# A change to a kernel

A Trainium2 kernel in Tile for eight cores. Each change is traced through the code before it is run; then its result is given, and at the end why.

## The inputs

From the reference program:

~~~python
kernel_name = 'mk_prb_d1_jaxref_r4_628b53'
~~~

The reference program's inputs, by name, type and shape, before any split over the cores:

~~~text
L0_attn_x: bfloat16 [4, 1024, 512]
L0_attn_Wq: bfloat16 [512, 512]
L0_attn_bq: bfloat16 [512]
L0_attn_Wk: bfloat16 [512, 512]
L0_attn_bk: bfloat16 [512]
L0_attn_Wv: bfloat16 [512, 512]
L0_attn_bv: bfloat16 [512]
L0_attn_Wo: bfloat16 [512, 512]
L0_attn_bo: bfloat16 [512]
L0_ffn_gate_w: bfloat16 [8, 512]
L0_ffn_w1: bfloat16 [8, 704, 512]
L0_ffn_w2: bfloat16 [8, 512, 352]
~~~

## The kernel

This version passes the check below.

~~~python
import contextlib
import numpy as np
import ml_dtypes
import concourse.bass as bass
from concourse import mybir
from concourse.libnrt import PhysicalAddress
from concourse.masks import make_identity
from concourse.replica_groups import get_dma_mask_from_physical, logical_to_physical_core_id
BF = mybir.dt.bfloat16
F32 = mybir.dt.float32
I32 = mybir.dt.int32
U32 = mybir.dt.uint32
I16 = mybir.dt.int16
AF = mybir.ActivationFunctionType
ALU = mybir.AluOpType
AX = mybir.AxisListType
CAP = 176
NS = 8 * CAP
SCALE = 1.0 / np.sqrt(32.0)
def input_shard_spec():
    return {
        "L0_attn_x": (("core_a", "core_b"), None, None),
        "L0_attn_Wq": ("hbm", None),
        "L0_attn_Wk": ("hbm", None),
        "L0_attn_Wv": ("hbm", None),
        "L0_attn_bq": ("hbm",),
        "L0_attn_bk": ("hbm",),
        "L0_attn_bv": ("hbm",),
    }
def _tables():
    bf = ml_dtypes.bfloat16
    pos = np.arange(1024)
    cq = np.zeros((128, 1024), np.float32)
    ck = np.zeros((128, 1024), np.float32)
    sel = np.zeros((2, 128, 9, 32), np.float32)
    cq[24] = 1.0
    ck[0] = (pos // 128) * 128
    ck[1] = pos % 128
    ck[2] = 1.0
    for j, src in enumerate([0, 1, 0, 1, 2, 2, 2, 2, 2, 2]):
        sel[:, src, 8, j] = 1.0
    for r in range(16):
        cq[25 + r] = np.where(r > pos // 64, -128.0, 0.0)
        ck[3 + r] = (pos // 64 == r) * 1.0
        sel[:, 25 + r, 0:8, 10 + r] = 1.0
        sel[:, 3 + r, 8, 10 + r] = 1.0
    for h in range(8):
        s = 2.0 ** (-0.5 * (h + 1))
        rem = -(s * pos.astype(np.float64))
        for j in range(3):
            piece = rem.astype(np.float32).astype(bf)
            cq[3 * h + j] = piece.astype(np.float32)
            rem = rem - piece.astype(np.float64)
        sh = np.float32(s).astype(bf).astype(np.float64)
        sl = np.float32(s - sh).astype(bf).astype(np.float64)
        for hf in range(2):
            f = 2.0 ** (-4 * hf)
            sel[hf, 24, h, 0:2] = sh * f
            sel[hf, 24, h, 2:4] = sl * f
            for j in range(3):
                sel[hf, 3 * h + j, h, 4 + j] = f
    return cq.astype(bf), ck.astype(bf), sel.reshape(2, 128, 288).astype(bf)
def _target(arm, r):
    rank = arm.logical % 8
    phys = logical_to_physical_core_id(arm.logical - rank + r)
    pa = PhysicalAddress.from_phys(phys)
    mask = get_dma_mask_from_physical(arm.pa.phys, phys)
    return dict(pid=pa.pnc, routing_id=pa.rid, dma_engine_mask=mask), bin(mask).count("1")
def kernel(tc, ins, outs):
    nc = tc.nc
    out = outs[0]
    x = ins["L0_attn_x"][0]
    w1 = ins["L0_ffn_w1"]
    w2 = ins["L0_ffn_w2"]
    cq_np, ck_np, sel_np = _tables()
    cq_d = nc.inline_tensor(cq_np, name="tab_cq")
    ck_d = nc.inline_tensor(ck_np, name="tab_ck")
    sel_d = nc.inline_tensor(sel_np, name="tab_sel")
    par_np = np.zeros((128, 4), np.float32)
    odd = (np.arange(128) // 32) % 2
    for ab in range(2):
        par_np[:, ab] = odd == ab
        par_np[:, 2 + ab] = np.where(odd == ab, SCALE, 1.0)
    par_d = nc.inline_tensor(par_np, name="tab_par")
    pid = nc.partition_id()
    hf = pid % 2
    fh = (pid + 1) % 2
    with (
        tc.sbuf_pool(name="cst", bufs=1) as cst,
        tc.sbuf_pool(name="wk2", bufs=2) as wk2,
        tc.sbuf_pool(name="wk4", bufs=4) as wk4,
        tc.psum_pool(name="psS", bufs=2) as psS,
        tc.psum_pool(name="psO", bufs=2) as psO,
        tc.psum_pool(name="psM", bufs=2) as psM,
        tc.tile_pool(name="dr", bufs=1, space=bass.MemoryType.DRAM) as dr,
        contextlib.ExitStack() as ctx,
    ):
        elym = tc.sbuf_pool(name="ely", bufs=1)
        ely = elym.__enter__()
        gw = ely.tile([8, 512], BF, name="gw")
        nc.scalar.dma_start(out=gw[:], in_=ins["L0_ffn_gate_w"][:, :])
        xa = ely.tile([128, 8, 512], BF, name="xa")
        xv = x.rearrange("(i h p) e -> p h i e", h=2, p=128)
        nc.sync.dma_start(out=xa[:, 0:4].unsqueeze(1), in_=xv[:, bass.ds(hf, 1)])
        nc.sync.dma_start(out=xa[:, 4:8].unsqueeze(1), in_=xv[:, bass.ds(fh, 1)])
        wT = {}
        for nm in ("Wk", "Wq", "Wv"):
            t = ely.tile([128, 4, 256], BF, name=f"{nm}T")
            nc.sync.dma_start_transpose(out=t[:], in_=ins[f"L0_attn_{nm}"][:, :])
            wT[nm] = t
        par = cst.tile([128, 4], F32, name="par")
        nc.scalar.dma_start(out=par[:], in_=par_d[:, :])
        ck = ely.tile([128, 1024], BF, name="ck")
        cq = ely.tile([128, 1024], BF, name="cq")
        sel = ely.tile([128, 288], BF, name="sel")
        nc.scalar.dma_start(out=sel[:].unsqueeze(1), in_=sel_d.rearrange("h p c -> p h c")[:, bass.ds(hf, 1)])
        nc.scalar.dma_start(out=ck[:], in_=ck_d[:, :])
        nc.scalar.dma_start(out=cq[:], in_=cq_d[:, :])
        bqk = ely.tile([128, 2, 2], BF, name="bqk")
        for w, nm in enumerate(("bq", "bk")):
            nc.gpsimd.dma_start(out=bqk[:, w, :], in_=ins[f"L0_attn_{nm}"].rearrange("(g p) -> p g", p=128))
        bvb = ely.tile([128, 256], BF, name="bvb")
        nc.gpsimd.dma_start(out=bvb[:], in_=ins["L0_attn_bv"].rearrange("(o d) -> o d", o=1).broadcast_to([128, 256]))
        bob = ely.tile([128, 512], BF, name="bob")
        nc.gpsimd.dma_start(out=bob[:], in_=ins["L0_attn_bo"].rearrange("(o d) -> o d", o=1).broadcast_to([128, 512]))
        zt = ely.tile([128, 512], BF, name="zt")
        nc.gpsimd.memset(zt[:], 0.0)
        xe_d = dr.tile([3 * NS, 512], BF, name="xe_d")
        y_d = dr.tile([3 * NS, 512], BF, name="y_d")
        nc.scalar.dma_start(out=xe_d[0:NS, :].rearrange("(p r) e -> p r e", p=128), in_=zt[:].unsqueeze(1).to_broadcast([128, 11, 512]))
        idt = cst.tile([128, 128], BF, name="idt")
        make_identity(nc, idt[:])
        onesb = ely.tile([128, 128], BF, name="onesb")
        nc.vector.memset(onesb[:], 1.0)
        ltri = ely.tile([128, 128], BF, name="ltri")
        cmask = cst.tile([128, 128], BF, name="cmask")
        nc.gpsimd.affine_select(out=ltri[:], in_=onesb[:], pattern=[[1, 128]], compare_op=ALU.is_gt, fill=0.0, base=0, channel_multiplier=-1)
        nc.gpsimd.affine_select(out=cmask[:], in_=onesb[:], pattern=[[1, 128]], compare_op=ALU.is_ge, fill=0.0, base=0, channel_multiplier=-1)
        iota8 = cst.tile([128, 8], F32, name="iota8")
        nc.gpsimd.iota(iota8[:], pattern=[[1, 8]], base=0, channel_multiplier=0, allow_small_or_imprecise_dtypes=True)
        epst = cst.tile([128, 1], F32, name="epst")
        nc.vector.memset(epst[:], 1e-5)
        V = cst.tile([128, 8, 8, 64], BF, name="V")
        nc.gpsimd.memset(V[:, :, :, 32:64], 0.0)
        nc.gpsimd.memset(V[:, :, :, 32:33], 1.0)
        gsum = ely.tile([8, 1], F32, name="gsum")
        nc.vector.reduce_sum(gsum[:], gw[:], axis=AX.X)
        gc = ely.tile([8, 512], F32, name="gc")
        nc.vector.tensor_scalar(out=gsum[:], in0=gsum[:], scalar1=1.0 / 512, scalar2=None, op0=ALU.mult)
        nc.vector.tensor_scalar(out=gc[:], in0=gw[:], scalar1=gsum[:], scalar2=None, op0=ALU.subtract)
        ghl = ely.tile([8, 2, 512], BF, name="ghl")
        nc.vector.tensor_copy(ghl[:, 0, :], gc[:])
        nc.vector.tensor_tensor(ghl[:, 1, :], gc[:], ghl[:, 0, :], op=ALU.subtract)
        gps = psM.tile([128, 4, 2, 8], BF, name="gps", tag="M")
        for k in range(4):
            for v in range(2):
                nc.tensor.transpose(gps[:, k, v, :], ghl[:, v, 128 * k : 128 * k + 128], idt[0:8, 0:8])
        gT = ely.tile([128, 4, 16], BF, name="gT")
        nc.vector.tensor_copy(gT[:], gps[:].rearrange("p k v e -> p k (v e)"))
        xoT = ely.tile([128, 4, 512], BF, name="xoT")
        for t in range(4):
            tp = psM.tile([128, 4, 128], BF, name="tp", tag="M")
            for k in range(4):
                nc.tensor.transpose(tp[:, k, :], xa[:, t, 128 * k : 128 * k + 128], idt[:])
            nc.scalar.copy(xoT[:, :, 128 * t : 128 * t + 128], tp[:])
        lps = psM.tile([128, 4, 16], F32, name="lps", tag="M")
        for t in range(4):
            for k in range(4):
                nc.tensor.matmul(lps[:, t, :], lhsT=xoT[:, k, 128 * t : 128 * t + 128], rhs=gT[:, k, :], start=k == 0, stop=k == 3)
        st = ely.tile([128, 8, 6], F32, name="st")
        mv = ely.tile([128, 8, 2], F32, name="mv")
        rstd = cst.tile([128, 8], F32, name="rstd")
        xn = cst.tile([128, 8, 512], BF, name="xn")
        def stats(hh):
            for t in range(4 * hh, 4 * hh + 4):
                nc.vector.bn_stats(st[:, t, :], xa[:, t, :])
                nc.vector.bn_aggr(mv[:, t, :], st[:, t, :])
            sl = slice(4 * hh, 4 * hh + 4)
            nc.scalar.activation(rstd[:, sl], mv[:, sl, 1], AF.Sqrt, bias=epst[:], scale=1.0)
        def norm(hh):
            sl = slice(4 * hh, 4 * hh + 4)
            nc.vector.reciprocal(rstd[:, sl], rstd[:, sl])
            for t in range(4 * hh, 4 * hh + 4):
                nc.vector.tensor_scalar(out=xn[:, t, :], in0=xa[:, t, :], scalar1=mv[:, t, 0:1], scalar2=rstd[:, t : t + 1], op0=ALU.subtract, op1=ALU.mult)
        stats(0)
        norm(0)
        lg2 = ely.tile([128, 4, 16], F32, name="lg2")
        nc.vector.tensor_copy(lg2[:], lps[:])
        lg = ely.tile([128, 4, 8], F32, name="lg")
        nc.vector.tensor_tensor(lg[:], lg2[:, :, 0:8], lg2[:, :, 8:16], op=ALU.add)
        mx = cst.tile([128, 4, 8], F32, name="mx")
        mi = ely.tile([128, 4, 8], U32, name="mi")
        for t in range(4):
            nc.vector.max_with_indices(mx[:, t, :], mi[:, t, :], lg[:, t, :])
        ef = ely.tile([128, 4, 2], F32, name="ef")
        nc.vector.tensor_copy(ef[:], mi[:, :, 0:2])
        msk = ely.tile([128, 2, 4, 8], F32, name="msk")
        for j in range(2):
            nc.vector.tensor_tensor(msk[:, j], iota8[:].unsqueeze(1).to_broadcast([128, 4, 8]), ef[:, :, j : j + 1].to_broadcast([128, 4, 8]), op=ALU.is_equal)
        mb = ely.tile([128, 4, 8], BF, name="mb")
        nc.vector.tensor_tensor(mb[:], msk[:, 0], msk[:, 1], op=ALU.add)
        pps = psM.tile([128, 4, 8], F32, name="pps", tag="M")
        for t in range(4):
            for s in range(t):
                nc.tensor.matmul(pps[:, t, :], lhsT=onesb[:], rhs=mb[:, s, :], start=s == 0, stop=False)
            nc.tensor.matmul(pps[:, t, :], lhsT=ltri[:], rhs=mb[:, t, :], start=t == 0, stop=True)
        pos = ely.tile([128, 2, 4, 8], F32, name="pos")
        for j in range(2):
            nc.vector.tensor_tensor(pos[:, j], msk[:, j], pps[:], op=ALU.mult)
        pj = ely.tile([128, 2, 4], F32, name="pj")
        nc.vector.reduce_sum(pj[:], pos[:], axis=AX.X)
        ov = ely.tile([128, 2, 4], F32, name="ov")
        row = ely.tile([128, 2, 4], F32, name="row")
        nc.vector.scalar_tensor_tensor(out=row[:], in0=ef[:].rearrange("p t j -> p j t"), scalar=float(CAP), in1=pj[:], op0=ALU.mult, op1=ALU.add)
        for c in (CAP, 2 * CAP):
            nc.vector.tensor_scalar(out=ov[:], in0=pj[:], scalar1=float(c), scalar2=float(NS - CAP), op0=ALU.is_ge, op1=ALU.mult)
            nc.vector.tensor_tensor(row[:], row[:], ov[:], op=ALU.add)
        rowi = cst.tile([128, 2, 4], I32, name="rowi")
        nc.vector.tensor_copy(rowi[:], row[:])
        scat = []
        for t in range(4):
            for j in range(2):
                si = nc.gpsimd.indirect_dma_start(out=xe_d[:], out_offset=bass.IndirectOffsetOnAxis(ap=rowi[:, j, t : t + 1], axis=0), in_=xn[:, t, :], in_offset=None)
                for p_ in scat:
                    tc.declare_no_dep(si.ins, p_.ins, reason="slot rows are distinct")
                scat.append(si)
        stats(1)
        norm(1)
        xnT = [cst.tile([128, 4, 2, 2, 128], BF, name=f"xnT{c}") for c in range(2)]
        for t in (0, 1, 4, 5, 2, 3, 6, 7):
            i, own = t % 4, t < 4
            tp = psM.tile([128, 4, 128], BF, name="tp", tag="M")
            for k in range(4):
                nc.tensor.transpose(tp[:, k, :], xn[:, t, 128 * k : 128 * k + 128], idt[:])
            nc.vector.tensor_copy(xnT[i // 2][:, :, i % 2, bass.ds(hf if own else fh, 1), :], tp[:].unsqueeze(2))
        w1T = [None] * 8
        w2T = [None] * 8
        xeT = [None] * 8
        def load_expert(e):
            a = cst.tile([128, 4, 704], BF, name=f"w1T{e}")
            nc.sync.dma_start_transpose(out=a[:], in_=w1[e])
            b = cst.tile([128, 3, 512], BF, name=f"w2T{e}")
            nc.sync.dma_start_transpose(out=b[:, 0:2, :], in_=w2[e][:, 0:256])
            nc.sync.dma_start_transpose(out=b[:, 2:3, :], in_=w2[e][:, 224:352])
            nc.gpsimd.memset(b[0:32, 2, :], 0.0)
            w1T[e], w2T[e] = a, b
        def load_xe(e):
            a = cst.tile([128, 4, CAP], BF, name=f"xeT{e}")
            nc.sync.dma_start_transpose(out=a[:], in_=xe_d[CAP * e : CAP * e + CAP, :])
            xeT[e] = a
        for e in range(5):
            load_expert(e)
        for e in range(5):
            load_xe(e)
        for e in range(5, 8):
            load_expert(e)
            load_xe(e)
        WoT = cst.tile([128, 4, 512], BF, name="WoT")
        nc.sync.dma_start_transpose(out=WoT[:], in_=ins["L0_attn_Wo"][:, :])
        bqkf = ely.tile([128, 2, 2, 2], F32, name="bqkf")
        for w in range(2):
            for ab in range(2):
                pc = 2 + ab if w == 0 else ab
                nc.vector.tensor_scalar(out=bqkf[:, w, ab, :], in0=bqk[:, w, :], scalar1=par[:, pc : pc + 1], scalar2=par[:, ab : ab + 1], op0=ALU.mult, op1=ALU.mult)
        QT = cst.tile([128, 2, 2, 1024], BF, name="QT")
        KT = cst.tile([128, 2, 2, 1024], BF, name="KT")
        for half in range(2):
            cs = slice(512 * half, 512 * half + 512)
            xh = xnT[half][:].rearrange("p k i h c -> p k (i h c)")
            for nm, dst, ctab in (("Wk", KT, ck), ("Wq", QT, cq)):
                for g in range(2):
                    ps = psS.tile([128, 2, 512], F32, name="pqk", tag="S")
                    for k in range(4):
                        for j in range(4):
                            nc.tensor.matmul(ps[32 * j : 32 * j + 32, j % 2, :], lhsT=wT[nm][:, k, 128 * g + 32 * j : 128 * g + 32 * j + 32], rhs=xh[:, k, :], start=k == 0, stop=k == 3, tile_position=(0, 32 * j))
                    for j in range(4):
                        ar = 32 * (j ^ 1)
                        hsel = 4 * g + j if nm == "Wq" else 8
                        nc.tensor.matmul(ps[ar : ar + 32, j % 2, :], lhsT=sel[:, 32 * hsel : 32 * hsel + 32], rhs=ctab[:, cs], start=True, stop=True, tile_position=(0, ar))
                    for ab in range(2):
                        if nm == "Wq":
                            nc.scalar.activation(dst[:, g, ab, cs], ps[:, ab, :], AF.Identity, bias=bqkf[:, 0, ab, g : g + 1], scale=par[:, 2 + ab : 3 + ab])
                        else:
                            nc.vector.tensor_scalar(out=dst[:, g, ab, cs], in0=ps[:, ab, :], scalar1=bqkf[:, 1, ab, g : g + 1], scalar2=None, op0=ALU.add)
        for t in range(8):
            ps = psM.tile([128, 256], F32, name="pv", tag="M")
            xh = xnT[t // 4][:].rearrange("p k i h c -> p k (i h c)")
            for k in range(4):
                nc.tensor.matmul(ps[:], lhsT=xh[:, k, 128 * (t % 4) : 128 * (t % 4) + 128], rhs=wT["Wv"][:, k, :], start=k == 0, stop=k == 3)
            nc.vector.tensor_tensor(V[:, t, :, 0:32], ps[:].rearrange("p (h d) -> p h d", h=8), bvb[:].rearrange("p (h d) -> p h d", h=8), op=ALU.add)
        xb = cst.tile([128, 4, 512], F32, name="xb")
        nc.gpsimd.tensor_tensor(xb[:], xa[:, 0:4], bob[:].unsqueeze(1).to_broadcast([128, 4, 512]), op=ALU.add)
        wts = cst.tile([128, 2, 4], F32, name="wts")
        ee = cst.tile([128, 4], F32, name="ee")
        nc.vector.tensor_tensor(ee[:], mx[:, :, 1], mx[:, :, 0], op=ALU.subtract)
        nc.vector.tensor_tensor(ee[:], ee[:], rstd[:, 0:4], op=ALU.mult)
        nc.scalar.activation(ee[:], ee[:], AF.Exp)
        nc.vector.tensor_scalar(out=wts[:, 0], in0=ee[:], scalar1=1.0, scalar2=2.0, op0=ALU.add, op1=ALU.mult)
        nc.vector.reciprocal(wts[:, 0], wts[:, 0])
        nc.vector.tensor_tensor(wts[:, 1], wts[:, 0], ee[:], op=ALU.mult)
        elym.__exit__(None, None, None)
        late = ctx.enter_context(tc.sbuf_pool(name="late", bufs=1))
        Ox = late.tile([128, 4, 2, 256], BF, name="Ox")
        res = late.tile([128, 4, 512], BF, name="res")
        fin = late.tile([128, 4, 8, 512], BF, name="fin")
        O2 = cst.tile([128, 4, 2, 256], BF, name="O2")
        hbuf = {}
        def expert_chunk(e, c):
            if c == 0:
                hbuf[e] = wk2.tile([128, 3, CAP], BF, name="h")
            h = hbuf[e]
            if c < 3:
                c0 = (0, 128, 224)[c]
                gu = psM.tile([128, 2, CAP], F32, name="gu", tag="M")
                for v in range(2):
                    for k in range(4):
                        nc.tensor.matmul(gu[:, v, :], lhsT=w1T[e][:, k, 352 * v + c0 : 352 * v + c0 + 128], rhs=xeT[e][:, k, :], start=k == 0, stop=k == 3)
                th = wk4.tile([128, CAP], BF, name="th")
                nc.scalar.activation(th[:], gu[:, 0, :], AF.Tanh, scale=0.5)
                ga = wk4.tile([128, CAP], BF, name="ga")
                nc.vector.scalar_tensor_tensor(out=ga[:], in0=th[:], scalar=1.0, in1=gu[:, 0, :], op0=ALU.add, op1=ALU.mult)
                nc.vector.tensor_tensor(h[:, c, :], ga[:], gu[:, 1, :], op=ALU.mult)
                return
            for q in range(2):
                yp = psM.tile([88, 512], F32, name="yp", tag="M")
                for m in range(3):
                    nc.tensor.matmul(yp[:], lhsT=h[:, m, 88 * q : 88 * q + 88], rhs=w2T[e][:, m, :], start=m == 0, stop=m == 2)
                ys = wk4.tile([88, 512], BF, name="ys", tag="row")
                if q == 0:
                    nc.vector.tensor_copy(ys[:], yp[:])
                else:
                    nc.scalar.copy(ys[:], yp[:])
                nc.sync.dma_start(out=y_d[CAP * e + 88 * q : CAP * e + 88 * q + 88, :], in_=ys[:])
        pts, ops_, obs = {}, {}, {}
        def emit_s(u):
            i, hp, m = u
            g, ab = hp // 2, hp % 2
            diag = m == i
            w = 384 if diag else 512
            sp = psS.tile([128, 2, 512], F32, name="sp", tag="S")
            for kk in range(2):
                kt = 2 * m + kk
                q0 = 256 * i + (128 if diag and kk else 0)
                nq = 256 * (i + 1) - q0
                for j in range(2):
                    rows = slice(64 * j, 64 * j + 64)
                    nc.tensor.matmul(sp[:, j, 256 * kk : 256 * kk + nq], lhsT=KT[rows, g, ab, 128 * kt : 128 * kt + 128], rhs=QT[rows, g, ab, q0 : q0 + nq], start=True, stop=True)
            pt = wk4.tile([128, 2, 512], BF, name="pt")
            nc.scalar.activation(pt[:, :, 0:w], sp[:, :, 0:w], AF.Exp)
            if diag:
                mk = cmask[:].unsqueeze(1).to_broadcast([128, 2, 128])
                for c in (0, 256):
                    nc.vector.tensor_tensor(pt[:, :, c : c + 128], pt[:, :, c : c + 128], mk, op=ALU.mult)
            pts[u] = pt
        def emit_pv(u):
            i, hp, m = u
            g, ab = hp // 2, hp % 2
            diag = m == i
            pt = pts.pop(u)
            if m == 0:
                ops_[i, hp] = psO.tile([128, 512], F32, name="op", tag="O")
            op = ops_[i, hp]
            for kk in range(2):
                for j in range(2):
                    hl = 4 * g + 2 * j + ab
                    q0 = 128 if diag and kk else 0
                    nc.tensor.matmul(op[64 * j : 64 * j + 64, q0:256], lhsT=V[:, 2 * m + kk, hl, :], rhs=pt[:, j, 256 * kk : 256 * kk + 256 - q0], start=m == 0 and kk == 0, stop=diag and kk == 1, tile_position=(0, 64 * j), skip_group_check=True)
            if diag:
                ob = wk4.tile([128, 256], BF, name="ob")
                nc.vector.tensor_copy(ob[:], op[:, 0:256])
                obs[i, hp] = ob
        def finish(i, hp):
            g, ab = hp // 2, hp % 2
            ob = obs.pop((i, hp))
            tp = psM.tile([128, 2, 2, 64], BF, name="tpo", tag="M")
            for qq in range(2):
                nc.tensor.transpose(tp[:, qq].rearrange("p j d -> p (j d)"), ob[:, 128 * qq : 128 * qq + 128], idt[:])
            rc = wk4.tile([128, 2, 2, 1], F32, name="rc")
            nc.vector.reciprocal(rc[:], tp[:, :, :, 32:33])
            ov_ = O2[:, i].rearrange("p q (g j a d) -> p q g j a d", g=2, j=2, a=2)[:, :, g, :, ab, :]
            nc.vector.tensor_tensor(ov_, tp[:, :, :, 0:32], rc[:].to_broadcast([128, 2, 2, 32]), op=ALU.mult)
        def combine(cc_unused=None):
            for t in (3, 2, 1, 0):
                for j in range(2):
                    yg = wk4.tile([128, 512], BF, name="yg", tag="row")
                    nc.gpsimd.indirect_dma_start(out=yg[:], out_offset=None, in_=y_d[:], in_offset=bass.IndirectOffsetOnAxis(ap=rowi[:, j, t : t + 1], axis=0))
                    nc.vector.scalar_tensor_tensor(out=xb[:, t, :], in0=yg[:], scalar=wts[:, j, t : t + 1], in1=xb[:, t, :], op0=ALU.mult, op1=ALU.add)
        with tc.collective(replica_groups=[list(range(8))], shared_outs=[Ox[:], fin[:]], sems=8) as cc:
            def exchange(i):
                for arm in tc.SwitchCoreId([mybir.EngineType.Pool], n=128):
                    rank = arm.logical % 8
                    h = rank % 2
                    for dst, qq in ((rank ^ 1, 1 - h), (rank, h)):
                        kw, n = _target(arm, dst)
                        cc.remote_dma(Ox[:, i, h, :], O2[:, i, qq, :], remote_sem=cc.sems[i], **kw)
            def project(i):
                cc.wait_inc(cc.sems[i], 32, acquire=[Ox[:, i]])
                tp = psM.tile([128, 4, 128], BF, name="tp", tag="M")
                for k in range(4):
                    nc.tensor.transpose(tp[:, k, :], Ox[:, i, k // 2, 128 * (k % 2) : 128 * (k % 2) + 128], idt[:])
                oT = wk2.tile([128, 4, 128], BF, name="oT")
                nc.vector.tensor_copy(oT[:], tp[:])
                wp = psM.tile([128, 512], F32, name="wp", tag="M")
                for k in range(4):
                    nc.tensor.matmul(wp[:], lhsT=oT[:, k, :], rhs=WoT[:, k, :], start=k == 0, stop=k == 3)
                nc.vector.tensor_tensor(res[:, i, :], wp[:], xb[:, i, :], op=ALU.add)
                for arm in tc.SwitchCoreId([mybir.EngineType.Pool], n=128):
                    rank = arm.logical % 8
                    kw, n = _target(arm, 0)
                    cc.remote_dma(fin[:, i, rank, :], res[:, i, :], remote_sem=cc.sems[4 + i], **kw)
            def store(i):
                for arm in tc.SwitchCoreId([mybir.EngineType.Pool], n=128):
                    rank = arm.logical % 8
                    if rank == 0:
                        tot = sum(bin(get_dma_mask_from_physical(logical_to_physical_core_id(arm.logical + r), arm.pa.phys)).count("1") for r in range(8))
                        cc.wait_inc(cc.sems[4 + i], tot, acquire=[fin[:, i]])
                        for h in range(2):
                            ov_ = out.rearrange("b (i h p) e -> p i h b e", i=4, h=2)[:, i, h]
                            nc.gpsimd.dma_start(out=ov_, in_=fin[:, i].rearrange("p (b h) e -> p h b e", h=2)[:, h])
            units = [(i, hp, m) for i in (3, 2, 1, 0) for hp in range(4) for m in range(i + 1)]
            pairs = [units[2 * n : 2 * n + 2] for n in range(20)]
            chunks = [(e, c) for e in range(8) for c in range(4)]
            FIRST, PER = 4, 3
            todo = []
            for u in pairs[0]:
                emit_s(u)
            combined = False
            for n in range(20):
                ch = []
                if n >= FIRST:
                    for _ in range(PER):
                        if chunks:
                            ch.append(chunks.pop(0))
                for c in ch[:1]:
                    expert_chunk(*c)
                for u in pairs[n]:
                    emit_pv(u)
                if n + 1 < 20:
                    for u in pairs[n + 1]:
                        emit_s(u)
                for c in ch[1:]:
                    expert_chunk(*c)
                for u in pairs[n]:
                    if u[2] == u[0]:
                        finish(u[0], u[1])
                        if u[1] == 3:
                            exchange(u[0])
                            todo.append(u[0])
                if not chunks and not combined:
                    combine()
                    combined = True
                elif combined and todo and n < 19:
                    project(todo[0])
                    todo.pop(0)
            for i in todo:
                project(i)
            for i in (3, 2, 1, 0):
                store(i)
~~~

## The check

Each version is built for the chip and then run in the instruction-level simulator with its race detector on. The run must end, and the outputs must be finite and agree with the reference within bounds. A version can fail by a data race, a semaphore race, a deadlock, NaN or inf, wrong values, a read of memory that it has not written, or a refusal by the build. The simulator fills memory that was never written with NaN and refuses most reads of bytes that still belong to an earlier tile. Tile gives a tile its slot at its first write; tiles of one tag take their slots in the order in which the code first writes them, while other ready work may be reordered; a deadlock over slots is found when the kernel is built. The race detector takes semaphore waits and drains, with what follows from them, as order. Queue order serves between TensorE's matmuls and transposes, except in the row-tile case below; on another engine it does not order a compute instruction's write after an earlier compute instruction's read, whatever the distance. It also counts as data races, when nothing orders them, two engines on one PSUM bank and 32-partition quadrant, reads included; two matmuls from different row tiles of one tiling mode into one bank and quadrant; and two Pool instructions in which different Q7 cores both read or both write the same 16 partitions, the cores being counted from each operand's start partition. A wait on an engine's compute instruction covers its earlier compute instructions. Most reads of SBUF or PSUM bytes last written under another tensor's name are refused, padding included.

## Change 1, to the kernel above

~~~diff
--- before.py
+++ after.py
@@ -143,6 +143,8 @@
         V = cst.tile([128, 8, 8, 64], BF, name="V")
         nc.gpsimd.memset(V[:, :, :, 32:64], 0.0)
         nc.gpsimd.memset(V[:, :, :, 32:33], 1.0)
+        xb = cst.tile([128, 4, 512], F32, name="xb")
+        nc.gpsimd.tensor_tensor(xb[:], xa[:, 0:4], bob[:].unsqueeze(1).to_broadcast([128, 4, 512]), op=ALU.add)
         gsum = ely.tile([8, 1], F32, name="gsum")
         nc.vector.reduce_sum(gsum[:], gw[:], axis=AX.X)
         gc = ely.tile([8, 512], F32, name="gc")
@@ -241,8 +243,14 @@
             nc.sync.dma_start_transpose(out=a[:], in_=w1[e])
             b = cst.tile([128, 3, 512], BF, name=f"w2T{e}")
             nc.sync.dma_start_transpose(out=b[:, 0:2, :], in_=w2[e][:, 0:256])
-            nc.sync.dma_start_transpose(out=b[:, 2:3, :], in_=w2[e][:, 224:352])
-            nc.gpsimd.memset(b[0:32, 2, :], 0.0)
+            if e < 7:
+                o = e * 512 * 352 + 256
+                v = w2.rearrange("e h i -> (e h i)")[o : o + 512 * 352].rearrange("(h i) -> h i", i=352)[:, 0:128]
+            else:
+                v = w2[e][:, 224:352]
+            nc.sync.dma_start_transpose(out=b[:, 2:3, :], in_=v)
+            if e == 7:
+                nc.gpsimd.memset(b[0:32, 2, :], 0.0)
             w1T[e], w2T[e] = a, b
         def load_xe(e):
             a = cst.tile([128, 4, CAP], BF, name=f"xeT{e}")
@@ -257,6 +265,14 @@
             load_xe(e)
         WoT = cst.tile([128, 4, 512], BF, name="WoT")
         nc.sync.dma_start_transpose(out=WoT[:], in_=ins["L0_attn_Wo"][:, :])
+        wts = cst.tile([128, 2, 4], F32, name="wts")
+        ee = cst.tile([128, 4], F32, name="ee")
+        nc.vector.tensor_tensor(ee[:], mx[:, :, 1], mx[:, :, 0], op=ALU.subtract)
+        nc.vector.tensor_tensor(ee[:], ee[:], rstd[:, 0:4], op=ALU.mult)
+        nc.scalar.activation(ee[:], ee[:], AF.Exp)
+        nc.vector.tensor_scalar(out=wts[:, 0], in0=ee[:], scalar1=1.0, scalar2=2.0, op0=ALU.add, op1=ALU.mult)
+        nc.vector.reciprocal(wts[:, 0], wts[:, 0])
+        nc.vector.tensor_tensor(wts[:, 1], wts[:, 0], ee[:], op=ALU.mult)
         bqkf = ely.tile([128, 2, 2, 2], F32, name="bqkf")
         for w in range(2):
             for ab in range(2):
@@ -288,113 +304,109 @@
             for k in range(4):
                 nc.tensor.matmul(ps[:], lhsT=xh[:, k, 128 * (t % 4) : 128 * (t % 4) + 128], rhs=wT["Wv"][:, k, :], start=k == 0, stop=k == 3)
             nc.vector.tensor_tensor(V[:, t, :, 0:32], ps[:].rearrange("p (h d) -> p h d", h=8), bvb[:].rearrange("p (h d) -> p h d", h=8), op=ALU.add)
-        xb = cst.tile([128, 4, 512], F32, name="xb")
-        nc.gpsimd.tensor_tensor(xb[:], xa[:, 0:4], bob[:].unsqueeze(1).to_broadcast([128, 4, 512]), op=ALU.add)
-        wts = cst.tile([128, 2, 4], F32, name="wts")
-        ee = cst.tile([128, 4], F32, name="ee")
-        nc.vector.tensor_tensor(ee[:], mx[:, :, 1], mx[:, :, 0], op=ALU.subtract)
-        nc.vector.tensor_tensor(ee[:], ee[:], rstd[:, 0:4], op=ALU.mult)
-        nc.scalar.activation(ee[:], ee[:], AF.Exp)
-        nc.vector.tensor_scalar(out=wts[:, 0], in0=ee[:], scalar1=1.0, scalar2=2.0, op0=ALU.add, op1=ALU.mult)
-        nc.vector.reciprocal(wts[:, 0], wts[:, 0])
-        nc.vector.tensor_tensor(wts[:, 1], wts[:, 0], ee[:], op=ALU.mult)
         elym.__exit__(None, None, None)
         late = ctx.enter_context(tc.sbuf_pool(name="late", bufs=1))
         Ox = late.tile([128, 4, 2, 256], BF, name="Ox")
         res = late.tile([128, 4, 512], BF, name="res")
         fin = late.tile([128, 4, 8, 512], BF, name="fin")
-        O2 = cst.tile([128, 4, 2, 256], BF, name="O2")
+        O2 = cst.tile([128, 8, 256], BF, name="O2")
         hbuf = {}
         def expert_chunk(e, c):
             if c == 0:
                 hbuf[e] = wk2.tile([128, 3, CAP], BF, name="h")
             h = hbuf[e]
+            w3 = 96 if e < 7 else 128
             if c < 3:
-                c0 = (0, 128, 224)[c]
+                c0 = (0, 128, 352 - w3)[c]
+                n = (128, 128, w3)[c]
                 gu = psM.tile([128, 2, CAP], F32, name="gu", tag="M")
                 for v in range(2):
                     for k in range(4):
-                        nc.tensor.matmul(gu[:, v, :], lhsT=w1T[e][:, k, 352 * v + c0 : 352 * v + c0 + 128], rhs=xeT[e][:, k, :], start=k == 0, stop=k == 3)
+                        nc.tensor.matmul(gu[0:n, v, :], lhsT=w1T[e][:, k, 352 * v + c0 : 352 * v + c0 + n], rhs=xeT[e][:, k, :], start=k == 0, stop=k == 3)
                 th = wk4.tile([128, CAP], BF, name="th")
-                nc.scalar.activation(th[:], gu[:, 0, :], AF.Tanh, scale=0.5)
+                nc.scalar.activation(th[0:n], gu[0:n, 0, :], AF.Tanh, scale=0.5)
                 ga = wk4.tile([128, CAP], BF, name="ga")
-                nc.vector.scalar_tensor_tensor(out=ga[:], in0=th[:], scalar=1.0, in1=gu[:, 0, :], op0=ALU.add, op1=ALU.mult)
-                nc.vector.tensor_tensor(h[:, c, :], ga[:], gu[:, 1, :], op=ALU.mult)
+                nc.vector.scalar_tensor_tensor(out=ga[0:n], in0=th[0:n], scalar=1.0, in1=gu[0:n, 0, :], op0=ALU.add, op1=ALU.mult)
+                nc.vector.tensor_tensor(h[0:n, c, :], ga[0:n], gu[0:n, 1, :], op=ALU.mult)
                 return
             for q in range(2):
                 yp = psM.tile([88, 512], F32, name="yp", tag="M")
                 for m in range(3):
-                    nc.tensor.matmul(yp[:], lhsT=h[:, m, 88 * q : 88 * q + 88], rhs=w2T[e][:, m, :], start=m == 0, stop=m == 2)
+                    n = 128 if m < 2 else w3
+                    nc.tensor.matmul(yp[:], lhsT=h[0:n, m, 88 * q : 88 * q + 88], rhs=w2T[e][0:n, m, :], start=m == 0, stop=m == 2)
                 ys = wk4.tile([88, 512], BF, name="ys", tag="row")
                 if q == 0:
                     nc.vector.tensor_copy(ys[:], yp[:])
                 else:
                     nc.scalar.copy(ys[:], yp[:])
                 nc.sync.dma_start(out=y_d[CAP * e + 88 * q : CAP * e + 88 * q + 88, :], in_=ys[:])
+        units = []
+        for qb in (1, 0):
+            for hp in range(4):
+                us = [[(kt, 0, 0)] for kt in range(4 * qb)]
+                us += [[(4 * qb, 0, 0)], [(4 * qb + 1, 128, 0), (4 * qb + 3, 384, 384)], [(4 * qb + 2, 256, 0)]]
+                for n, u in enumerate(us):
+                    units.append((qb, hp, n == 0, n == len(us) - 1, u))
         pts, ops_, obs = {}, {}, {}
-        def emit_s(u):
-            i, hp, m = u
+        def emit_s(un):
+            qb, hp, first, last, pieces = units[un]
             g, ab = hp // 2, hp % 2
-            diag = m == i
-            w = 384 if diag else 512
             sp = psS.tile([128, 2, 512], F32, name="sp", tag="S")
-            for kk in range(2):
-                kt = 2 * m + kk
-                q0 = 256 * i + (128 if diag and kk else 0)
-                nq = 256 * (i + 1) - q0
+            w = 0
+            for kt, q0, col in pieces:
+                nq = 512 - q0
+                w = col + nq
                 for j in range(2):
                     rows = slice(64 * j, 64 * j + 64)
-                    nc.tensor.matmul(sp[:, j, 256 * kk : 256 * kk + nq], lhsT=KT[rows, g, ab, 128 * kt : 128 * kt + 128], rhs=QT[rows, g, ab, q0 : q0 + nq], start=True, stop=True)
+                    nc.tensor.matmul(sp[:, j, col : col + nq], lhsT=KT[rows, g, ab, 128 * kt : 128 * kt + 128], rhs=QT[rows, g, ab, 512 * qb + q0 : 512 * qb + 512], start=True, stop=True)
             pt = wk4.tile([128, 2, 512], BF, name="pt")
             nc.scalar.activation(pt[:, :, 0:w], sp[:, :, 0:w], AF.Exp)
-            if diag:
-                mk = cmask[:].unsqueeze(1).to_broadcast([128, 2, 128])
-                for c in (0, 256):
-                    nc.vector.tensor_tensor(pt[:, :, c : c + 128], pt[:, :, c : c + 128], mk, op=ALU.mult)
-            pts[u] = pt
-        def emit_pv(u):
-            i, hp, m = u
+            for kt, q0, col in pieces:
+                if kt >= 4 * qb:
+                    nc.vector.tensor_tensor(pt[:, :, col : col + 128], pt[:, :, col : col + 128], cmask[:].unsqueeze(1).to_broadcast([128, 2, 128]), op=ALU.mult)
+            pts[un] = pt
+        def emit_pv(un):
+            qb, hp, first, last, pieces = units[un]
             g, ab = hp // 2, hp % 2
-            diag = m == i
-            pt = pts.pop(u)
-            if m == 0:
-                ops_[i, hp] = psO.tile([128, 512], F32, name="op", tag="O")
-            op = ops_[i, hp]
-            for kk in range(2):
+            pt = pts.pop(un)
+            if first:
+                ops_[qb, hp] = psO.tile([128, 512], F32, name="op", tag="O")
+            op = ops_[qb, hp]
+            for pn, (kt, q0, col) in enumerate(pieces):
                 for j in range(2):
                     hl = 4 * g + 2 * j + ab
-                    q0 = 128 if diag and kk else 0
-                    nc.tensor.matmul(op[64 * j : 64 * j + 64, q0:256], lhsT=V[:, 2 * m + kk, hl, :], rhs=pt[:, j, 256 * kk : 256 * kk + 256 - q0], start=m == 0 and kk == 0, stop=diag and kk == 1, tile_position=(0, 64 * j), skip_group_check=True)
-            if diag:
-                ob = wk4.tile([128, 256], BF, name="ob")
-                nc.vector.tensor_copy(ob[:], op[:, 0:256])
-                obs[i, hp] = ob
-        def finish(i, hp):
+                    nc.tensor.matmul(op[64 * j : 64 * j + 64, q0:512], lhsT=V[:, kt, hl, :], rhs=pt[:, j, col : col + 512 - q0], start=first, stop=last, tile_position=(0, 64 * j), skip_group_check=True)
+            if last:
+                ob = wk4.tile([128, 512], BF, name="ob")
+                nc.vector.tensor_copy(ob[:], op[:])
+                obs[qb, hp] = ob
+        def finish(qb, hp):
             g, ab = hp // 2, hp % 2
-            ob = obs.pop((i, hp))
-            tp = psM.tile([128, 2, 2, 64], BF, name="tpo", tag="M")
-            for qq in range(2):
-                nc.tensor.transpose(tp[:, qq].rearrange("p j d -> p (j d)"), ob[:, 128 * qq : 128 * qq + 128], idt[:])
-            rc = wk4.tile([128, 2, 2, 1], F32, name="rc")
+            ob = obs.pop((qb, hp))
+            tp = psM.tile([128, 4, 2, 64], BF, name="tpo", tag="M")
+            for n in range(4):
+                nc.tensor.transpose(tp[:, n].rearrange("p j d -> p (j d)"), ob[:, 128 * n : 128 * n + 128], idt[:])
+            rc = wk4.tile([128, 4, 2, 1], F32, name="rc")
             nc.vector.reciprocal(rc[:], tp[:, :, :, 32:33])
-            ov_ = O2[:, i].rearrange("p q (g j a d) -> p q g j a d", g=2, j=2, a=2)[:, :, g, :, ab, :]
-            nc.vector.tensor_tensor(ov_, tp[:, :, :, 0:32], rc[:].to_broadcast([128, 2, 2, 32]), op=ALU.mult)
-        def combine(cc_unused=None):
+            ov_ = O2[:, 4 * qb : 4 * qb + 4].rearrange("p q (g j a d) -> p q g j a d", g=2, j=2, a=2)[:, :, g, :, ab, :]
+            nc.vector.tensor_tensor(ov_, tp[:, :, :, 0:32], rc[:].to_broadcast([128, 4, 2, 32]), op=ALU.mult)
+        def combine():
             for t in (3, 2, 1, 0):
                 for j in range(2):
                     yg = wk4.tile([128, 512], BF, name="yg", tag="row")
                     nc.gpsimd.indirect_dma_start(out=yg[:], out_offset=None, in_=y_d[:], in_offset=bass.IndirectOffsetOnAxis(ap=rowi[:, j, t : t + 1], axis=0))
                     nc.vector.scalar_tensor_tensor(out=xb[:, t, :], in0=yg[:], scalar=wts[:, j, t : t + 1], in1=xb[:, t, :], op0=ALU.mult, op1=ALU.add)
-        with tc.collective(replica_groups=[list(range(8))], shared_outs=[Ox[:], fin[:]], sems=8) as cc:
-            def exchange(i):
+        with tc.collective(replica_groups=[list(range(8))], shared_outs=[Ox[:], fin[:]], sems=6) as cc:
+            def exchange(qb):
                 for arm in tc.SwitchCoreId([mybir.EngineType.Pool], n=128):
                     rank = arm.logical % 8
                     h = rank % 2
-                    for dst, qq in ((rank ^ 1, 1 - h), (rank, h)):
+                    for dst, par_ in ((rank ^ 1, 1 - h), (rank, h)):
                         kw, n = _target(arm, dst)
-                        cc.remote_dma(Ox[:, i, h, :], O2[:, i, qq, :], remote_sem=cc.sems[i], **kw)
+                        src = O2[:, 4 * qb : 4 * qb + 4].rearrange("p (i h) d -> p h i d", h=2)[:, par_]
+                        cc.remote_dma(Ox[:, 2 * qb : 2 * qb + 2, h, :], src, remote_sem=cc.sems[4 + qb], **kw)
+                cc.wait_inc(cc.sems[4 + qb], 32, acquire=[Ox[:, 2 * qb : 2 * qb + 2]])
             def project(i):
-                cc.wait_inc(cc.sems[i], 32, acquire=[Ox[:, i]])
                 tp = psM.tile([128, 4, 128], BF, name="tp", tag="M")
                 for k in range(4):
                     nc.tensor.transpose(tp[:, k, :], Ox[:, i, k // 2, 128 * (k % 2) : 128 * (k % 2) + 128], idt[:])
@@ -407,52 +419,55 @@
                 for arm in tc.SwitchCoreId([mybir.EngineType.Pool], n=128):
                     rank = arm.logical % 8
                     kw, n = _target(arm, 0)
-                    cc.remote_dma(fin[:, i, rank, :], res[:, i, :], remote_sem=cc.sems[4 + i], **kw)
+                    cc.remote_dma(fin[:, i, rank, :], res[:, i, :], remote_sem=cc.sems[i], **kw)
             def store(i):
                 for arm in tc.SwitchCoreId([mybir.EngineType.Pool], n=128):
                     rank = arm.logical % 8
                     if rank == 0:
                         tot = sum(bin(get_dma_mask_from_physical(logical_to_physical_core_id(arm.logical + r), arm.pa.phys)).count("1") for r in range(8))
-                        cc.wait_inc(cc.sems[4 + i], tot, acquire=[fin[:, i]])
+                        cc.wait_inc(cc.sems[i], tot, acquire=[fin[:, i]])
                         for h in range(2):
                             ov_ = out.rearrange("b (i h p) e -> p i h b e", i=4, h=2)[:, i, h]
                             nc.gpsimd.dma_start(out=ov_, in_=fin[:, i].rearrange("p (b h) e -> p h b e", h=2)[:, h])
-            units = [(i, hp, m) for i in (3, 2, 1, 0) for hp in range(4) for m in range(i + 1)]
-            pairs = [units[2 * n : 2 * n + 2] for n in range(20)]
             chunks = [(e, c) for e in range(8) for c in range(4)]
-            FIRST, PER = 4, 3
+            FIRST, PER = 1, 3
+            NP = len(units) // 2
             todo = []
-            for u in pairs[0]:
-                emit_s(u)
-            combined = False
-            for n in range(20):
-                ch = []
-                if n >= FIRST:
-                    for _ in range(PER):
-                        if chunks:
-                            ch.append(chunks.pop(0))
-                for c in ch[:1]:
-                    expert_chunk(*c)
-                for u in pairs[n]:
-                    emit_pv(u)
-                if n + 1 < 20:
-                    for u in pairs[n + 1]:
-                        emit_s(u)
-                for c in ch[1:]:
-                    expert_chunk(*c)
-                for u in pairs[n]:
-                    if u[2] == u[0]:
-                        finish(u[0], u[1])
-                        if u[1] == 3:
-                            exchange(u[0])
-                            todo.append(u[0])
-                if not chunks and not combined:
-                    combine()
-                    combined = True
-                elif combined and todo and n < 19:
-                    project(todo[0])
-                    todo.pop(0)
-            for i in todo:
-                project(i)
-            for i in (3, 2, 1, 0):
-                store(i)
+            with tc.manual_schedule(engines={mybir.EngineType.PE, mybir.EngineType.Pool}):
+                emit_s(0)
+                emit_s(1)
+                combined = False
+                for n in range(NP):
+                    ch = []
+                    if n >= FIRST:
+                        for _ in range(PER):
+                            if chunks:
+                                ch.append(chunks.pop(0))
+                    for c in ch[:1]:
+                        expert_chunk(*c)
+                    for un in (2 * n, 2 * n + 1):
+                        emit_pv(un)
+                    if n + 1 < NP:
+                        for un in (2 * n + 2, 2 * n + 3):
+                            emit_s(un)
+                    for c in ch[1:]:
+                        expert_chunk(*c)
+                    if n > 0 and todo and combined and n % 2:
+                        project(todo.pop(0))
+                    for un in (2 * n, 2 * n + 1):
+                        qb, hp, first, last, _ = units[un]
+                        if last:
+                            finish(qb, hp)
+                            if hp == 3:
+                                exchange(qb)
+                                todo += [2 * qb + 1, 2 * qb]
+                    if not chunks and not combined:
+                        combine()
+                        combined = True
+                    if n == NP - 1:
+                        store(3)
+                        store(2)
+                for i in todo:
+                    project(i)
+                for i in todo:
+                    store(i)
~~~

### Trace

1. Hunks, in order.
   - `xb` (cst, F32) and its Pool add move up to just after the `V` memsets.
   - `w2T` block 2 for e<7 now comes from a flat view of `w2`, with no memset. e=7 is unchanged.
   - `wts`/`ee` move before `bqkf`.
   - `O2` becomes [128, 8, 256].
   - `expert_chunk` uses 96 rows for c=2 when e<7.
   - Attention units are rebuilt over 512-query blocks (tags S, O, pt, and `ob`, which doubles).
   - `finish` handles four tiles (tag M, `rc`).
   - `exchange(qb)` uses sems 4 and 5 and holds the wait. `project` and `store` use sems 0 to 3, and `sems=6`.
   - The main loop gets FIRST=1, `manual_schedule` for PE and Pool, and earlier stores.

2. Early `xb`. Its inputs are `xa[:, 0:4]`, written by the first sync DMA, and `bob`, written by a gpsimd DMA. Both are issued above the new place. All operands are in SBUF, which Pool may access, and start at partition 0, so neighbouring Pool instructions give each Q7 core its own 16 partitions. `combine` still rewrites `xb` only later. Nothing is read before it is written.

3. Flat `w2` view. For e=0, o=256; row h covers elements 352h+256 to 352h+383. Columns 0..95 are i=256..351 and columns 96..127 are the next row's i=0..31. Is the end in bounds? For e=6, o+512*352 = 7*180224+256, below 8*180224. For e=7 it would pass the end, and the `else` branch takes `224:352`. The view is [512, 128] bf16, a multiple of 16 in both dims. The start is 512 bytes past a row start.

4. Are the stray rows 96..127 of `b[:, 2]` used? The reader is `w2T[e][0:n, m, :]` with n=w3=96 for m=2, e<7. Correspondingly `c0 = 352 - w3` = 256, n=96, and `w1T` columns reach 352v+352, ending at 704 for v=1. `h[0:96, 2, :]` is written and `h[0:n, m, ...]` reads exactly that. For e=7, c0=224 with n=128, and the 32 duplicated rows are zeroed by the kept memset. Each i is counted once: 128+128+96 for e<7, and 352 for e=7.

5. PSUM in the chunk. `gu` is 2*176*4=1408 bytes, one bank. `gu[0:96]` is written and read on 96 rows only. The v=1 start clears bits after the v=0 group is complete, so no sum is lost. A 96-row contraction starts at partition 0, like the 128-row matmuls of its `yp` group, so no second row-tile position enters that bank.

6. `wts` early. It reads `mx` (written for t 0..3) and `rstd[:, 0:4]` after `norm(0)`. `norm(1)` touches only 4:8. Same values as before.

7. Units. qb=1 has 4+3=7 per hp, qb=0 has 3, so the total is 28+12=40 and NP=20.
   - First unit (kt 0, q0 0): full 512 columns, `start=first`, so each j clears its own quadrants and writes every column.
   - Middle [(5,128,0),(7,384,384)]: columns 0..383 and 384..511 are both written, and w=512 is exactly covered.
   - Last (6,256,0): w=256, and PV writes `op[..., 256:512]` from `pt[:, j, 0:256]`.
   - Does any pair (kt, query tile) go missing? Tile 7 (q 384..511) gets kt 0..4, 5, 7 and 6. Tile 5 gets 0..4 and 5. These are right for causality.
   - The mask falls on `col : col + 128`, the diagonal tile in each case.

8. Could row tiles collide in `sp`? The j rows 0..63 and 64..127 write `sp[:, j]`, one 2 KiB bank per j, and both pieces in a bank share j. The two row tiles never share a bank. In PV, the two j outputs are in different quadrants. The `ob` copy reads `op` under Tile's dependency on all the matmuls. Banks total 4+2+2=8.

9. `finish`. `tpo` is 4*128*2=1024 bytes. Transpose n takes query tile n into `tp[:, n]`. The reciprocal reads column 32, the ones column of `V`. `O2[:, 4qb:4qb+4]` split as (g j a d) matches hl=4g+2j+ab. Operand shapes are [128,4,2,32] on all sides, with only one input in PSUM.

10. `exchange`. The source is `(i h) d -> h i d` with `par_`, giving [128, 2, 256], and the destination is `Ox[:, 2qb:2qb+2, h, :]`, the same shape. Tile 4qb+2i+par_ goes to pair 2qb+i, as before. Each core receives one DMA from itself and one from rank^1, so 32 is the full sum, as it was per pair. Sems 4 and 5 receive nothing else; sems 0 to 3 receive only `fin` increments. No wait can be met by foreign increments.

11. Does the Pool wait inside `exchange` lock two cores? Both sends precede `cc.wait_inc` in Pool order. Each peer's send depends on its own attention and its earlier combine, and at n=19 also on the arrivals of `exchange(1)`, never on the wait it feeds, so no cycle forms. The acquire covers both pairs that `project` later reads.

12. Loop by hand. Chunks: n=1..10 take 30, n=11 takes the last 2, and `combine()` follows at n=11. Unit 27 ends qb=1 at n=13: exchange(1), todo=[3,2]. n=15 projects 3 and n=17 projects 2. n=19 finds todo empty, finishes hp 3, exchanges 0, todo=[1,0], and issues store(3), store(2). After the loop come project(1), project(0), store(1), store(0). Every block is projected and stored once, and `combine` precedes every project.

13. Is a fixed PE/Pool order closed on slots? PV(2n), PV(2n+1) precede S(2n+2), S(2n+3), so four `pt` slots and two `sp` slots suffice. `ob` is consumed in its own trip. `row`: all `ys` precede the `yg` gathers, which wait on `y_d` writes whose matmuls are earlier on PE. project(3) on PE waits for the Pool wait from n=13, which needs only earlier PE work. On rank 0, store(3) waits for peers' project(3), which does not need rank 0's later Pool work; exchange(0) is already issued. No cycle appears.

14. Remote writes and transposes. The Trainium skill's hang page warns against X-bar transposes beside remote writes. A core's first send now comes after `combine`, whose gathers need all experts' weights. `WoT`'s transpose is not covered by that chain, though entry to the collective and the builder's own ordering stand as before; those lines are not printed.

15. Space. `ob` adds 512 bytes times 4, about 2 KiB; `O2` is unchanged in size. The large tiles with `late` come to roughly 204,000 of about 212,800 bytes, more than 5 KiB free.

16. Weighing. No fault was found. The riskiest new access is the overrunning `w2` view, closed by `w2T[e][0:n, m, :]` with n=96 and by the e=7 branch. Next is the Pool wait inside `exchange`, closed by both sends preceding it. What remains is how `manual_schedule` treats the core switches, which the printed lines do not show. The forecast is a pass.

Verdict before the run: it passes the check (chance of passing: 79 in 100).

### Result

The version was refused by the build.

~~~text
AssertionError: expected contiguous dims after the partition dim: ap=[[2048, 128], [512, 2], [1, 256]]
~~~

## Trying a fix

The message rejects an access pattern with a gap after its partition dim: 128 partitions at pitch 2048, two blocks 512 apart, each 256 long. In `exchange(qb)`, `O2` is [128, 8, 256], pitch 2048, and taking one `par_` from `(i h)` steps over two 256-element tiles. `Ox[:, 2 * qb : 2 * qb + 2, h, :]` has exactly the same pattern, so the message fits either operand, and both need mending. The change set it off by merging two pairs into one `cc.remote_dma`; the earlier sends moved one 256-element run. A repair needs contiguous operands on both sides. One send per pair supplies that without changing either layout. Each core then receives four sends of 16 on `cc.sems[4 + qb]`, so the wait must count 64. The `fin` sends are already contiguous.

~~~diff
--- before.py
+++ after.py
@@ -404,7 +404,7 @@
                     for dst, par_ in ((rank ^ 1, 1 - h), (rank, h)):
                         kw, n = _target(arm, dst)
-                        src = O2[:, 4 * qb : 4 * qb + 4].rearrange("p (i h) d -> p h i d", h=2)[:, par_]
-                        cc.remote_dma(Ox[:, 2 * qb : 2 * qb + 2, h, :], src, remote_sem=cc.sems[4 + qb], **kw)
-                cc.wait_inc(cc.sems[4 + qb], 32, acquire=[Ox[:, 2 * qb : 2 * qb + 2]])
+                        for i in range(2):
+                            cc.remote_dma(Ox[:, 2 * qb + i, h, :], O2[:, 4 * qb + 2 * i + par_, :], remote_sem=cc.sems[4 + qb], **kw)
+                cc.wait_inc(cc.sems[4 + qb], 64, acquire=[Ox[:, 2 * qb : 2 * qb + 2]])
             def project(i):
                 tp = psM.tile([128, 4, 128], BF, name="tp", tag="M")
~~~

Each send now names one contiguous 256-element run per partition on both sides, the form the passing kernel used. The tile `4 * qb + 2 * i + par_` matches the order that `finish` writes. The new risk is the count: two sources, two sends each and 16 per send give 64, all needed before `Ox` is read. No space is added. What remains is a fault hidden behind the assertion, most likely in the scheduled order or the final stores; a pass is more likely. Chance of passing: 75 in 100.

The patched version passed the check.

The run confirms that 256-element runs on both sides pass, with a wait for 64; the patched version was not run on a chip. It does not show which operand the build tested, so that both needed mending is not proven. The patch cures the fault for the check. It gives up the merged transfer: a core issues four sends per block instead of two. Storing each half's two tiles side by side in `O2` and `Ox` would be another place to mend.

## Why change 1 failed

An operand of the exchange must be contiguous after the partition dim. The rule is known from the message, which names no call. The patch changed only the operands of `cc.remote_dma` and the count of the wait, and the refusal went, so the refused pattern was that of one of those operands. In the kernel before the change, `Ox[:, i, h, :]` and `O2[:, i, qq, :]` were each a single run per partition, which protected them.

On a chip. The build refuses this version, so no program exists and nothing reaches a chip.

The trace in hindsight. Step 10 went wrong. It quoted the rearranged source, recorded "[128, 2, 256]" and closed on "the same shape". Equal shapes were taken as enough for a legal remote operand; the steps were never worked out. The change from one run to two per transfer was visible before the build.

Steps 11, 13 and 16 treat `cc.wait_inc` in `exchange` as a Pool wait. By default it executes nothing and holds no engine; this core's later accesses of the acquired `Ox` wait for the count. The finding of no cycle there rested on a wrong mechanism. Step 12's counts hold, and so does step 10's 32 for two merged sends per receiver; the patched version needs 64 because it sends each pair separately.

To carry over. When a change merges several `cc.remote_dma` sends between SBUF tiles into one, write out the [step, count] pattern of source and destination from the tile declarations and check that everything after the partition dim is one contiguous run; matching shapes do not show it.
